# A change to a kernel

A Trainium2 kernel in raw Bass. Each change is traced through the code before it is run; then its result is given, and at the end why.

## The inputs

The reference program's inputs, by name, type and shape:

~~~text
x: float32 [8, 256, 256]
ctx_1024: float32 [8, 256, 256]
mask_BxS2_bf1: bool [8, 256]
L0_attn_w_cq: float32 [256, 96]
L0_attn_g_qnorm: float32 [96]
L0_attn_w_dq_nope: float32 [96, 512]
L0_attn_w_dq_rope: float32 [96, 1024]
L0_attn_w_ckv: float32 [256, 32]
L0_attn_g_kvnorm: float32 [32]
L0_attn_w_dk_nope: float32 [32, 512]
L0_attn_w_dv: float32 [32, 512]
L0_attn_w_krope: float32 [256, 64]
L0_attn_w_imp: float32 [256, 1]
L0_attn_w_selk: float32 [256, 1536]
L0_attn_w_selv: float32 [256, 512]
L0_attn_w_wink: float32 [256, 1536]
L0_attn_w_winv: float32 [256, 512]
L0_attn_w_gate: float32 [256, 3]
L0_attn_w_proj: float32 [512, 256]
L0_xattn_Wq: float32 [256, 256]
L0_xattn_bq: float32 [256]
L0_xattn_Wk: float32 [256, 256]
L0_xattn_bk: float32 [256]
L0_xattn_Wv: float32 [256, 256]
L0_xattn_bv: float32 [256]
L0_xattn_Wo: float32 [256, 256]
L0_xattn_bo: float32 [256]
L0_ffn_W1: float32 [8, 256, 1024]
L0_ffn_b1: float32 [8, 1024]
L0_ffn_W2: float32 [8, 1024, 256]
L0_ffn_b2: float32 [8, 256]
L0_ffn_Wr: float32 [256, 8]
L0_ffn_br: float32 [8]
~~~

## The kernel

This version passes the check below. Parts that the changes do not touch are left out, as marked.

~~~python
from contextlib import ExitStack
import numpy as np
import concourse.bass as bass
from concourse import mybir
F32 = mybir.dt.float32
F32R = mybir.dt.float32r
BF16 = mybir.dt.bfloat16
U8 = mybir.dt.uint8
ALU = mybir.AluOpType
ACT = mybir.ActivationFunctionType
AX = mybir.AxisListType.X
P = 128
NB, T, C = 8, 256, 256
NT = T // P
NC = C // P
# ... lines 16 to 18 left out
HW = NH * HD
QL, KL = 96, 32
KEEP = 64
# ... lines 22 to 25 left out
NE, HID = 8, 1024
NTOK = NB * T
TILES = NTOK // P
NHT = HID // P
# ... lines 30 to 32 left out
CH = 512
NCH = NTOK // CH
# ... lines 35 to 52 left out
PR_SLOTS = 4
# ... lines 54 to 56 left out
def prime(eng, sems):
    for s in sems:
        eng.sem_inc(s, PRIMED)
class Signal:
    def __init__(self, sem, per, base=0):
        self.sem, self.per, self.base = sem, per, base
    def at(self, i, k):
        return i * self.per + (k + self.base)
class BankPlan:
    def __init__(self, full, free):
        self.full, self.free = full, free
        self.place, self.count, self.ahead = {}, {}, {}
    def add(self, name, bank, ahead=False):
# ... lines 70 to 73 left out
    def bank(self, name):
# ... lines 75 to 88 left out
    def __init__(self, sem, per=0, i=0):
        self.sem, self.per, self.i, self.n = sem, per, i, 0
# ... lines 91 to 109 left out
        for half in range(2):
            if h >= HEAD_START:
                plan.add(("s", h, half), f"S{2 * (h % 2) + half}")
        for half in range(2):
# ... lines 114 to 142 left out
        for half in range(2):
# ... lines 144 to 147 left out
def placed(nc, ctx, name, shape, dt=F32):
    gap = -(-(-nc.sbuf_base // 32) * 32) % LINE
    if gap:
        ctx.enter_context(nc.sbuf_tensor(f"{name}_gap", [P, gap // 4], F32))
    return ctx.enter_context(nc.sbuf_tensor(name, shape, dt))
class Shared:
    def __init__(self, nc, ctx):
        base = -(-nc.sbuf_base // 32) * 32
        ctx.enter_context(nc.sbuf_tensor("arena", [P, 30208], F32))
        def put(name, at, shape, dt=F32):
# ... lines 158 to 172 left out
        self.w_raw = put("w_raw", 40960, [P, 4, 1024])
        self.w_hi0 = put("w_hi0", 57344, [P, 4, 1024], F32R)
        self.w_lo0 = put("w_lo0", 86016, [P, 4, 1024], F32R)
        self.mix_hi = put("mix_hi", 73728, [P, 3, 512], F32R)
        self.mix_lo = put("mix_lo", 79872, [P, 3, 512], F32R)
        self.turned = put("turned", 73728, [NE, NTOK])
        self.b2 = put("b2_sb", 104128, [P, NE, NC])
        self.share = put("share", 32768, [P, 2, 1024])
# ... lines 181 to 184 left out
        self.mv = put("mv2", 103808, [P, TILES, 2])
        self.ve = put("ve2", 103936, [P, TILES])
        self.rstd = put("rstd2", 104000, [P, TILES])
        self.half = put("half2", 104064, [P, TILES])
        self.x2 = put("x2", 104448, [P, TILES, C])
        def sb(name, shape, dt=F32):
            return placed(nc, ctx, name, shape, dt)
# ... lines 192 to 199 left out
def attention_stage(nc, outer, block, sh, w):
    ctx = ExitStack()
    with ctx:
        def sb(name, shape, dt=F32):
            return placed(nc, ctx, name, shape, dt)
        def sem(name):
            return outer.enter_context(nc.semaphore(name))
        BANKS = ("S0", "S1", "S2", "S3", "T0", "T1", "O", "X")
        pst = {b: ctx.enter_context(nc.psum_tensor(f"ps_{b}", [P, 512], F32)) for b in BANKS}
# ... lines 209 to 214 left out
        for name, bank in ((("x2T", 0, 0), "S2"), (("x2T", 0, 1), "S3"), (("x2T", 1, 0), "X"), (("x2T", 1, 1), "T1"),
                           (("x2T", 2, 0), "X"), (("x2T", 2, 1), "T1"), *((("route", j), "X") for j in range(EARLY))):
# ... lines 217 to 301 left out
        def rot_part(k, n):
            if k < 3:
                at = NT * T + k * (HW // PR_SLOTS)
                part = pr[0:n, :, at:at + HW // PR_SLOTS]
# ... lines 306 to 313 left out
        mv = sb("mv", [P, NT, 2])
        ve = sb("ve", [P, NT])
        rstd = sb("rstd", [P, NT])
# ... lines 317 to 367 left out
        UNITS = [("kw", 0), ("kw", 1), ("q", 0), ("q", 1), ("ks", 0)]
# ... lines 369 to 382 left out
        def _(sp):
# ... lines 384 to 419 left out
            def move(i, u, part):
                kind, half = UNITS[u]
                for j in range(STRIPS):
                    dst = slice(HD * part, HD * part + HD)
                    heads_ = slice(4 * j + 2 * half, 4 * j + 2 * half + 2)
                    to = kT[dst, heads_, KEEP:KEEP + T] if kind == "kw" else qT[dst, heads_, :]
# ... lines 426 to 438 left out
            def turn(i, load_x):
                sp.wait_ge(ctx_turned.sem, ctx_turned.at(i, 1))
                sp.sem_inc(s_pass, 1)
                sp.wait_ge(m_used.sem, m_used.at(i, 1))
                sp.sem_inc(s_pass, 1)
                load_ctx(i, 1)
                moves(i + 1)
                if load_x:
                    sp.wait_ge(plan.full_sem("xsel"), plan.after("xsel", i + 1))
                    sp.sem_inc(s_pass, 1)
                    sp.wait_ge(xres_sb.sem, xres_sb.at(i + 1, 1))
                    sp.sem_inc(s_pass, 1)
# ... lines 451 to 460 left out
            sp.dma_start(sh.w_raw[:, 0:2, :], w["W1"].rearrange("e (c p) h -> e p c h", p=P)[0]).then_inc(s_raw0, 16)
# ... lines 462 to 466 left out
        def _(pool):
# ... lines 468 to 491 left out
            def front(i):
# ... lines 493 to 495 left out
                pool.tensor_tensor(rs[:, :], ss[:, :], halves[:, :], ALU.pow).then_inc(rms_sb.sem, 1)
                def rope_sums(u):
                    rows_, n = unit_rows(u)
# ... lines 499 to 508 left out
                    pool.tensor_tensor(x1_, r[0], r[2], ALU.subtract).then_inc(rope_out.sem, 1)
# ... lines 510 to 516 left out
                    for g in range(2):
                        half = slice(2 * g, 2 * g + 2)
# ... lines 519 to 526 left out
            def normalise(i, h):
                pool.wait_ge(rden_sb.sem, rden_sb.at(i, h + 1))
                for n, (half, off, width, m, q, br) in enumerate(SEG):
                    p_ = pr[:, h % PR_SLOTS, SEG_AT[n]:SEG_AT[n] + width]
                    last = pool.tensor_tensor(p_, p_, rden[:, h % 2, n:n + 1].to_broadcast([P, width]),
                                              ALU.mult)
                last.then_inc(prob_sb.sem, 1)
# ... lines 534 to 544 left out
            def cross(i, following):
                pool.wait_ge(var_sb.sem, var_sb.at(i, 1))
                pool.tensor_tensor(rstd[:, :], ve[:, :], halves[:, 0:NT], ALU.pow).then_inc(rstd_sb.sem, 1)
# ... lines 548 to 599 left out
        def _(act):
            act.dma_start(w_kw[:, 0, :, :], w["wink"][0:P]).then_inc(w_mid_in, 16)
            act.dma_start(w_kw[:, 1, :, :], w["wink"][P:C]).then_inc(w_mid_in, 16)
# ... lines 603 to 614 left out
            def front(i):
                def nope(u):
                    rows_, n = unit_rows(u)
# ... lines 618 to 636 left out
                if i == 0:
                    act.wait_ge(s_absorb, 1)
                    act.copy(w_q[:, 3, :], pst["S0"][0:QL, :]).then_inc(s_absorbed, 1)
# ... lines 640 to 660 left out
                act.copy(xres[:, :, :], xin[:, :, :]).then_inc(xres_sb.sem, 1)
# ... lines 662 to 679 left out
            def heads_out(i, name, g):
                act.wait_ge(pv_done.sem, pv_done.at(i, NH + 8 * g + 8 if name == "ox" else 4 * g + 4))
                act.copy(oT[:, g, :], ps((name, g))[:, 0:T]).then_inc(plan.free_sem((name, g)), 1)
# ... lines 683 to 716 left out
            def cross(i, following):
# ... lines 718 to 731 left out
                act.sem_inc(plan.free_sem("qx"), 1)
# ... lines 733 to 744 left out
                def turn_probs_x(h):
# ... lines 746 to 751 left out
                    act.copy(pTx[:, h % PT_SLOTS, :], pst[turns.bank(f)][:, :]).then_inc(turns.free_sem(f), 1)
# ... lines 753 to 767 left out
            def split_high(piece):
                act.copy(sh.w_hi0[:, piece, :], sh.w_raw[:, piece, :]).then_inc(s_split0_hi, 1)
# ... lines 770 to 778 left out
            def expert_front():
                def high(j, c):
                    f = ("x2T", j, c)
                    act.wait_ge(late.full_sem(f), late.after(f, 0))
                    act.copy(sh.x_hi[:, c, CH * j:CH * j + CH], pst[late.bank(f)][:, :]).then_inc(s_hi, 1)
# ... lines 784 to 811 left out
        def _(dve):
            dve.memset(pst["T1"][:, :], 0.0).then_inc(s_wide, 1)
# ... lines 814 to 830 left out
            def front(i):
                c = Chain(s_front, FRONT_STEPS, i)
                def rope_products(u, k):
                    rows_, n = unit_rows(u)
# ... lines 835 to 862 left out
                    if (u, k) == (4, 1):
                        dve.wait_ge(sel_b.sem, sel_b.at(i, 1))
                        dve.sem_inc(plan.free_sem(f), 1)
# ... lines 866 to 872 left out
                def beaten_by(t):
                    dve.tensor_scalar(cmp1[:, t, :], srow[:, :], scol[:, t:t + 1], 0.0, ALU.is_gt, ALU.add,
                                      accum_out=above[:, t:t + 1]).then_inc(c.step(), 1)
                    dve.scalar_tensor_tensor(cmp2[:, t, :], srow[:, :], scol[:, t:t + 1], tie[:, t, :],
                                             ALU.is_equal, ALU.mult, accum_out=level[:, t:t + 1]).then_inc(c.step(), 1)
                dve.wait_ge(x_turned.sem, x_turned.at(i, 1))
                dve.tensor_copy(xT[:, :, :], pst["O"][:, :].rearrange("p (c t) -> p c t", c=NC)).then_inc(xT_done.sem, 1)
# ... lines 880 to 895 left out
                dve.tensor_scalar(ss[:, 0:2], ss[:, 0:2], 1.0 / QL, RMS_EPS, ALU.mult, ALU.add).then_inc(c.step(), 1)
# ... lines 897 to 910 left out
                dve.tensor_scalar(gl[:, 6:7], gl[:, 6:7], -1.0 / T, None, ALU.mult).then_inc(gate_max.sem, 1)
# ... lines 912 to 914 left out
                for n, (v, f) in enumerate(((xa, cos), (xa, sin), (xb, sin), (xb, cos))):
                    dve.scalar_tensor_tensor(ktmp[:, n, :, :], v, 1.0 / NH, f, ALU.mult, ALU.mult).then_inc(c.step(), 1)
                dve.wait_ge(c.sem, c.value())
                dve.tensor_tensor(k1r[:, :, HD:2 * HD], ktmp[:, 0], ktmp[:, 2], ALU.subtract).then_inc(c.step(), 1)
                dve.tensor_tensor(k1r[:, :, 2 * HD:3 * HD], ktmp[:, 1], ktmp[:, 3], ALU.add).then_inc(c.step(), 1)
                dve.wait_ge(rms_sb.sem, rms_sb.at(i, 1))
                for t in range(NT):
                    dve.scalar_tensor_tensor(lat[:, t, :], pa[:, t, 0:QL], rs[:, t:t + 1], g_q[:, :],
                                             ALU.mult, ALU.mult).then_inc(c.step(), 1)
                    dve.scalar_tensor_tensor(k1r[:, t, 3 * HD:P], pa[:, t, QL:QL + KL],
                                             rs[:, 2 + t:3 + t], g_kv[:, :], ALU.mult, ALU.mult).then_inc(c.step(), 1)
                dve.wait_ge(c.sem, c.value())
                dve.sem_inc(lat_sb.sem, 1)
# ... lines 928 to 960 left out
                for t in range(NT):
                    dve.tensor_scalar(pick[:, t, :], count[:, :], pos[:, t:t + 1], sel[:, t:t + 1],
                                      ALU.is_equal, ALU.mult).then_inc(c.step(), 1)
                dve.wait_ge(c.sem, c.value())
                dve.sem_inc(pick_sb.sem, 1)
# ... lines 966 to 988 left out
            def scores(i, h):
                if h >= 2 or not first_row(i):
                    dve.wait_ge(exp_done.sem, exp_done.at(i, h - 1))
                for n, (half, off, width, m, q, br) in enumerate(SEG):
                    f = ("s", h, half)
                    if n in (0, 3):
                        dve.wait_ge(plan.full_sem(f), plan.after(f, i))
                        dve.sem_inc(s_pass, 1)
# ... lines 997 to 1037 left out
            def variance(c):
                dve.wait_ge(c.sem, c.value())
                dve.sem_inc(s_pass, 1)
                for t in range(NT):
                    dve.bn_aggr(mv[:, t, :], st[:, t, 0:6]).then_inc(c.step(), 1)
# ... lines 1043 to 1045 left out
            def normalise(i, k, done):
                dve.wait_ge(rstd_sb.sem, rstd_sb.at(i, k))
                for t in range(NT):
                    dst = x1[:, t, :] if k == 1 else sh.x2[:, NT * i + t, :]
                    last = dve.tensor_scalar(dst, x1[:, t, :], mv[:, t, 0:1], rstd[:, t:t + 1],
                                             ALU.subtract, ALU.mult)
                last.then_inc(done.sem, 1)
            def cross(i, following):
# ... lines 1054 to 1061 left out
                dve.tensor_scalar(fill, mrow[:, :], 1.0, -MASK_FILL / X_SCALE,
                                  ALU.subtract, ALU.mult).then_inc(c.step(), 1)
                dve.tensor_copy(mrowf[:, :], mrow[:, :]).then_inc(c.step(), 1)
                dve.wait_ge(c.sem, c.value())
                dve.sem_inc(m_used.sem, 1)
# ... lines 1067 to 1081 left out
                def scores_x(h):
# ... lines 1083 to 1085 left out
                    dve.sem_inc(s_pass, 1)
# ... lines 1087 to 1092 left out
                def turn_probs_x(h):
# ... lines 1094 to 1099 left out
                    dve.tensor_copy(pTx[:, h % PT_SLOTS, :], pst[turns.bank(f)][:, :]).then_inc(turns.free_sem(f), 1)
# ... lines 1101 to 1161 left out
        def _(pe):
# ... lines 1163 to 1181 left out
            def product(i, name, m, n, lhs, rhs):
                pe.wait_ge(plan.free_sem(name), plan.before(name, i))
                ks = len(lhs)
                for k in range(ks):
                    last = mm(ps(name)[0:m, 0:n], lhs[k], rhs[k], k == 0, k == ks - 1)
                last.then_inc(plan.full_sem(name), 1)
# ... lines 1188 to 1198 left out
            def front(i):
                def turn_selected():
                    rows_, n = unit_rows(4)
                    pe.wait_ge(sel_nope.sem, sel_nope.at(i, 1))
                    for g in range(2):
# ... lines 1204 to 1206 left out
                        pe.sem_inc(s_pass, 1)
# ... lines 1208 to 1337 left out
            def head_step(i, k):
# ... lines 1339 to 1349 left out
                def values(h0):
# ... lines 1351 to 1356 left out
                    if h0 % 4 + QUAD == 4 and plan.bank(("o", g)) == "X":
                        pe.sem_inc(plan.full_sem(("o", g)), 1)
# ... lines 1359 to 1551 left out
    last = NB - 1
# ... lines 1553 to 1556 left out
def expert_stage(nc, outer, block, sh, ends, w, shares, out):
    ctx = outer
    if True:
        def sb(name, shape, dt=F32):
            return placed(nc, ctx, name, shape, dt)
        def sem(name):
            return ctx.enter_context(nc.semaphore(name))
        BANKS = ("H0", "H1", "H2", "H3", "Y0", "Y1", "Y2", "Y3")
        pst = {b: ctx.enter_context(nc.psum_tensor(f"ps_{b}", [P, 512], F32)) for b in BANKS}
        TT = CH // P
        TILES2 = 2 * TT
        NQ = NHT // 2
        STEPS = 2 * NE
        QUADS = STEPS * NQ
        DENSE = 2 * NQ
        RING = 2
        MIX = 3
# ... lines 1574 to 1576 left out
        for c in range(NC):
            pre.add(("x2T", c), f"Y{c}")
        pre.add("scores", "Y2")
        pre.add("route", "Y3")
        x2, x_hi, x_lo, w_raw, ident = sh.x2, sh.x_hi, sh.x_lo, sh.w_raw, sh.ident
        scT, b1, b2 = sh.turned, sh.b1, sh.b2
        w_hi, w_lo, mix_hi, mix_lo = sh.w_hi0, sh.w_lo0, sh.mix_hi, sh.mix_lo
        h_sb = sb("h_sb", [P, 4, CH])
        h_hi = sb("h_hi", [P, RING, 4, CH], F32R)
        h_lo = sb("h_lo", [P, RING, 4, CH], F32R)
        dif_hi = sb("dif_hi", [P, 2, 4, CH], F32R)
        dif_lo = sb("dif_lo", [P, 2, 4, CH], F32R)
        mix = sb("mix", [P, MIX, CH])
# ... lines 1590 to 1596 stand in the diff
        s_const = sem("consts2")
        s_hi = sem("x_hi_last")
        s_dve = sem("dve_chain2")
        s_exp = sem("route_exp")
        s_exp_in = sem("route_exp_in")
        s_rt = sem("route_done")
# ... lines 1603 to 1614 stand in the diff
            return g // DENSE, g // NQ % 2, g % NQ
# ... lines 1616 to 1622 stand in the diff
            return 4 * g + n
        def y_bank(g, b):
            return 4 * g + b + 1
        def slice_after(g):
            e, q = (g - NQ - 2) // DENSE, (g - NQ - 2) % DENSE
            return (e + 1, q) if g >= NQ + 2 and q < NQ and e + 1 < NE else None
        def slices(e, q):
            return (MIX * (NQ * (e - 1) + q + 1))
        def turned_bank(group):
            return ("H1", "H3", "H1", "H3", "H0", "H1", "H2", "H3")[group]
        def quarters(tensor):
            return tensor[:, 0:2, :].rearrange("p c (m h) -> p (c m) h", m=2)
        w1_v = w["W1"].rearrange("e (c p) h -> e p c h", p=P)
        w2_v = w["W2"].rearrange("e (t p) d -> e p t d", p=P)
        def given_up(eng, bank):
            eng.wait_ge(*ends.banks[bank])
        @block.sync
        def _(sp):
            prime(sp, [*pre.full.values(), *pre.free.values()])
            def load(e):
                sp.dma_start(w_raw[:, 0:2, :], w1_v[e]).then_inc(raw_in, 16)
                sp.dma_start(w_raw[:, 2:4, :].rearrange("p a (b d) -> p (a b) d", d=C), w2_v[e]).then_inc(raw_in, 16)
            sp.wait_ge(ends.split_lo, 4)
            load(1)
            sp.dma_start(b2[:, :, :], w["b2"]).then_inc(s_b2, 16)
            def load_share(s):
                sp.dma_start(share[:, s % 2, :], shares[s // 2, 2 * CH * (s % 2):2 * CH * (s % 2) + 2 * CH].partition_broadcast(P)
# ... lines 1650 to 1655 left out
            for e in range(1, NE):
                for s in (2 * e, 2 * e + 1):
                    sp.wait_ge(y_read, 4 * (s - 1))
                    load_share(s)
                if e + 1 < NE:
# ... lines 1661 to 1673 stand in the diff
            pool.memset(lower8[:, :, :], 1.0).then_inc(c.step(), 1)
            pool.memset(half[:, :], -0.5).then_inc(c.step(), 1)
            pool.wait_ge(c.sem, c.value())
            pool.affine_select(out=lower8[:, :, :], in_=lower8[:, :, :], compare_op=ALU.is_gt, fill=0.0,
                               base=0, pattern=[[1, NE], [-1, NE]], channel_multiplier=0).then_inc(c.step(), 1)
            def rstds(j):
                tiles = slice(TT * j, TT * j + TT)
                pool.wait_ge(s_var, j + 1)
                pool.tensor_tensor(rstd[:, tiles], ve[:, tiles], half[:, tiles], ALU.pow).then_inc(s_rstd, 1)
            def low_slice(e, q):
                pool.wait_ge(w_high, slices(e, q))
                cols, rows_ = slice(P * q, P * q + P), slice(C * q, C * q + C)
                pool.tensor_tensor(quarters(w_lo)[:, :, cols], quarters(w_raw)[:, :, cols],
                                   quarters(w_hi)[:, :, cols].bitcast(F32), ALU.subtract).then_inc(w_low, 1)
                pool.tensor_tensor(mix_lo[:, :, cols], mix[:, :, cols], mix_hi[:, :, cols].bitcast(F32),
                                   ALU.subtract).then_inc(w_low, 1)
                pool.tensor_tensor(w_lo[:, 2:4, rows_], w_raw[:, 2:4, rows_], w_hi[:, 2:4, rows_].bitcast(F32),
                                   ALU.subtract).then_inc(w_low, 1)
            for g in range(QUADS):
                for k in range(4):
                    pool.wait_ge(rect_sb, tiles_of(g, k + 1))
                    pool.tensor_tensor(h_lo[:, g % RING, k, :], h_sb[:, k, :], h_hi[:, g % RING, k, :].bitcast(F32),
                                       ALU.subtract).then_inc(low_sb, 1)
                if slice_after(g):
# ... lines 1698 to 1707 stand in the diff
                if g == 1:
                    for c in range(NC):
                        f = ("x2T", c)
                        act.wait_ge(pre.full_sem(f), pre.after(f, 0))
                        act.copy(x_hi[:, c, CH * LAST_ROWS:NTOK], pst[pre.bank(f)][:, :]).then_inc(s_hi, 1)
                if g == 1:
                    act.wait_ge(pre.full_sem("scores"), pre.after("scores", 0))
                    act.copy(scT[:, CH * LAST_ROWS:NTOK], pst["Y2"][0:NE, :]).then_inc(pre.free_sem("scores"), 1)
                if g == 3:
                    act.wait_ge(s_exp_in, 1)
# ... lines 1718 to 1723 stand in the diff
                if k == 0 and g >= RING:
                    act.wait_ge(y_part, y_bank(g - RING, 3))
                act.activation(h_hi[:, g % RING, k, :], src, ACT.Relu, bias=bias)
                act.activation(h_sb[:, k, :], src, ACT.Relu, bias=bias).then_inc(rect_sb, 1)
            for g in range(DENSE):
                for k in range(4):
                    act.wait_ge(full[k], g + 1)
                    if g:
# ... lines 1732 to 1745 stand in the diff
            def last_rows():
                for cc in range(NC):
                    f = ("x2T", cc)
                    dve.wait_ge(s_hi, cc + 1)
                    dve.tensor_tensor(x_lo[:, cc, CH * LAST_ROWS:NTOK], pst[pre.bank(f)][:, :],
                                      x_hi[:, cc, CH * LAST_ROWS:NTOK].bitcast(F32), ALU.subtract
# ... lines 1752 to 1754 left out
            def pair(k, a):
                return sm(k)[:, :, :].unsqueeze(3 if a else 2).to_broadcast([P, TILES, NE, NE])
            def route():
                dve.wait_ge(pre.full_sem("route"), pre.after("route", 0))
                ins = dve.tensor_tensor(sm(0), pst["Y3"][:, 0:TILES * NE].rearrange("p (t e) -> p t e", e=NE),
                                        sh.b_r[:, :].unsqueeze(1).to_broadcast([P, TILES, NE]), ALU.add)
# ... lines 1761 to 1767 left out
                dve.tensor_tensor(v[1], v[1], lower8[:, :, :].unsqueeze(1).to_broadcast([P, TILES, NE, NE]),
                                  ALU.mult).then_inc(c.step(), 1)
# ... lines 1770 to 1774 left out
                dve.scalar_tensor_tensor(small[:, 4, :], small[:, 3, :], 2.0, small[:, 0, :],
                                         ALU.is_lt, ALU.mult).then_inc(c.step(), 1)
                dve.wait_ge(c.sem, c.value())
                dve.tensor_reduce(small[:, 5, 0:TILES], sm(4), AX, ALU.max).then_inc(c.step(), 1)
                dve.wait_ge(c.sem, c.value())
                dve.tensor_tensor(sm(1), sm(4), small[:, 5, 0:TILES].unsqueeze(2).to_broadcast([P, TILES, NE]),
                                  ALU.subtract).then_inc(s_exp_in, 1)
                dve.wait_ge(s_exp, 1)
                dve.tensor_reduce(small[:, 5, 0:TILES], sm(2), AX, ALU.add).then_inc(c.step(), 1)
                dve.wait_ge(c.sem, c.value())
                dve.reciprocal(small[:, 5, TILES:2 * TILES], small[:, 5, 0:TILES]).then_inc(c.step(), 1)
                dve.wait_ge(c.sem, c.value())
                dve.tensor_tensor(sm(0), sm(2),
                                  small[:, 5, TILES:2 * TILES].unsqueeze(2).to_broadcast([P, TILES, NE]),
                                  ALU.mult).then_inc(c.step(), 1)
# ... lines 1790 to 1793 left out
            def variances(tiles):
                for t in tiles:
                    dve.bn_stats(st[:, t, :], x2[:, t, :]).then_inc(c.step(), 1)
                dve.wait_ge(c.sem, c.value())
                for t in tiles:
                    dve.bn_aggr(mv[:, t, :], st[:, t, :]).then_inc(c.step(), 1)
                dve.wait_ge(c.sem, c.value())
                a, b = tiles[0], tiles[-1] + 1
                dve.tensor_scalar(ve[:, a:b], mv[:, a:b, 1:2].rearrange("p t o -> p (t o)"), LN_EPS, None,
                                  ALU.add).then_inc(s_var, 1)
            def normalise(tiles, turn_):
                dve.wait_ge(s_rstd, turn_ + 1)
                for t in tiles:
                    ins = dve.tensor_scalar(x2[:, t, :], x2[:, t, :], mv[:, t, 0:1], rstd[:, t:t + 1],
                                            ALU.subtract, ALU.mult)
                ins.then_inc(s_out_sb, 1)
# ... lines 1810 to 1847 stand in the diff
                dve.wait_ge(c.sem, c.value())
            def differences(p, which):
                xh, xl = x_hi[:, :, :].bitcast(F32), x_lo[:, :, :].bitcast(F32)
                n1, n2 = (slice(2 * CH * p + CH * n, 2 * CH * p + CH * n + CH) for n in range(2))
                d = [mix[:, n, :] for n in range(3)]
                def split(n, src):
                    ready()
                    dve.tensor_copy(dif_hi[:, p, n, :], src).then_inc(c.step(), 1)
                    ready()
                    dve.tensor_tensor(dif_lo[:, p, n, :], src, dif_hi[:, p, n, :].bitcast(F32), ALU.subtract
                                      ).then_inc(dif_done, 1)
                if which == 0:
                    difference(d[0], xh[:, 0, n2], xh[:, 0, n1])
                    difference(d[1], xl[:, 0, n2], xl[:, 0, n1])
# ... lines 1862 to 1868 left out
                else:
                    difference(d[2], xh[:, 1, n1], d[1])
                    ready()
                    difference(d[2], d[2], xl[:, 1, n1], ALU.add)
                    split(3, d[2])
                    difference(d[0], xh[:, 1, n2], xh[:, 0, n2])
                    difference(d[1], xl[:, 1, n2], xl[:, 0, n2])
                    ready()
                    difference(d[0], d[0], d[1], ALU.add)
                    split(2, d[0])
                    dve.wait_ge(dif_done, 4 * p + 4)
            def mixed_weights(e):
                dve.wait_ge(raw_in, 32 * e)
                ready()
                a11, a21, a12, a22 = (quarters(w_raw)[:, n, :] for n in range(4))
                difference(mix[:, 0, :], a21, a22, ALU.add)
                difference(mix[:, 2, :], a11, a21)
# ... lines 1886 to 1923 stand in the diff
                    hidden_sums(g)
                if g == 0:
                    last_rows()
                if g == 1:
                    route()
                if g == 2:
# ... lines 1930 to 1942 stand in the diff
                    add_turned(0)
                    add_turned(1)
                    dve.wait_ge(turn_read, 4)
                    variances(range(0, TT))
                if g == QUADS - 2:
                    add_turned(2)
                    add_turned(3)
# ... lines 1950 to 1984 stand in the diff
                return pe.matmul(out_, lhsT, rhs, start=start, stop=stop)
            def split_terms(hi, lo):
                (a_hi, b_hi), (a_lo, b_lo) = hi, lo
                return ((a_hi, b_hi), (a_hi, b_lo), (a_lo, b_hi))
            def router():
                tok = slice(CH * LAST_ROWS, NTOK)
# ... lines 1991 to 1995 left out
                for n, (a, b) in enumerate(terms):
                    last = mm(pst["Y2"][0:NE, :], a, b, n == 0, n == len(terms) - 1)
# ... lines 1998 to 2018 left out
            def passes(bank, pieces):
# ... lines 2020 to 2022 left out
                last.then_inc(full[bank], 1)
            def hidden_dense(g):
# ... lines 2025 to 2027 left out
                for k in range(4):
# ... lines 2029 to 2034 left out
                    row = slice(CH * (k // 2) + P * q, CH * (k // 2) + P * q + P)
                    tok = slice(CH * (2 * p + k % 2), CH * (2 * p + k % 2) + CH)
                    passes(k, [((w_hi[:, c, row], x_hi[:, c, tok]), (w_lo[:, c, row], x_lo[:, c, tok]))
                               for c in range(NC)])
            def hidden(g):
                e, p, q = quad(g)
                if p == 0:
                    pe.wait_ge(w_low, slices(e, q))
                if g in (DENSE, DENSE + NQ):
                    pe.wait_ge(dif_done, 4 * p + 4)
# ... lines 2045 to 2051 stand in the diff
                s1, s2, s3 = ((mix_hi[:, n, cols], mix_lo[:, n, cols]) for n in range(3))
                b11, b21 = ((x_hi[:, c, n1], x_lo[:, c, n1]) for c in range(NC))
                b22 = (x_hi[:, 1, n2], x_lo[:, 1, n2])
                t1, t2, t3, t4 = ((dif_hi[:, p, n, :], dif_lo[:, p, n, :]) for n in range(4))
                def product(bank, a, b):
                    passes(bank, [((a[0], b[0]), (a[1], b[1]))])
                product(0, a11, b11)
                product(2, s1, t1)
                if g > QUADS - 3:
                    pe.wait_ge(turn_read, 4 * (g - QUADS + 3))
                product(1, a12, b21)
# ... lines 2063 to 2072 stand in the diff
                for g in gs:
                    e, p, q = quad(g)
                    col = slice(C * q + P * o, C * q + P * o + P)
                    for m in range(2):
                        terms += split_terms((w_hi[:, 2 + m, col], h_hi[:, g % RING, 2 * m + n, :]),
                                             (w_lo[:, 2 + m, col], h_lo[:, g % RING, 2 * m + n, :]))
                q0, q1 = quad(gs[0])[2], quad(gs[-1])[2]
                for k, (x, y) in enumerate(terms):
                    last = mm(pst[f"Y{b}"][:, :], x, y, q0 == 0 and k == 0, q1 == NQ - 1 and k == len(terms) - 1)
                last.then_inc(y_part, 1)
            def outputs(gs, banks=range(4)):
                s, q = gs[0] // NQ, gs[0] % NQ
# ... lines 2085 to 2087 left out
                for b in banks:
                    if q == 0 and s == 0:
                        bank_given_back(b)
                    elif q == 0:
                        pe.wait_ge(y_read, 4 * (s - 1) + b + 1)
                    output(gs, b)
            def turned_shares():
                pe.wait_ge(s_rt, 1)
                pe.wait_ge(rect_sb, tiles_of(3, 4))
                pe.transpose(pst["H3"][:, 0:P], rt[:, :, :].rearrange("p e t -> p (e t)"), ident[:, :]).then_inc(rt_full, 1)
# ... lines 2098 to 2113 left out
            for g in range(3, DENSE):
# ... lines 2115 to 2118 left out
            for g in range(DENSE, QUADS - 3):
                hidden(g)
                outputs([g - 1])
            for g in (QUADS - 3, QUADS - 2):
# ... lines 2123 to 2129 stand in the diff
            hidden(QUADS - 1)
            last = [QUADS - 1]
# ... lines 2132 to 2142 stand in the diff
    with ExitStack() as ctx:
        shared = Shared(nc, ctx)
        block = ctx.enter_context(nc.Block())
        ends = attention_stage(nc, ctx, block, shared, w)
        shares = nc.dram_tensor("shares", (NE, NTOK), F32).ap()
        expert_stage(nc, ctx, block, shared, ends, w, shares, out)
def _layouts(a):
    def heads(x, parts):
        return x.reshape(x.shape[0], NH, parts, HD).transpose(0, 2, 1, 3).reshape(x.shape[0], parts, HW)
    def strips(x, parts):
        return x.reshape(x.shape[0], NH, parts, HD)[:, STRIP_HEADS].transpose(0, 2, 1, 3).reshape(x.shape[0], parts, HW)
# ... lines 2154 to 2158 left out
    at, xa, ff = "L0_attn_w_", "L0_xattn_", "L0_ffn_"
# ... lines 2160 to 2190 left out
~~~

## The check

Each version is built for the chip and then run in the instruction-level simulator with its race detector on. The run must end, and the outputs must be finite and agree with the reference within bounds. A version can fail by a data race, a semaphore race, a deadlock, NaN or inf, wrong values, a read of memory that it has not written, or a refusal by the build. The simulator fills memory that was never written with NaN and refuses most reads of bytes that still belong to an earlier tile. The race detector takes semaphore waits and drains, with what follows from them, as order. Queue order serves between TensorE's matmuls and transposes, except in the row-tile case below; on another engine it does not order a compute instruction's write after an earlier compute instruction's read, whatever the distance. It also counts as data races, when nothing orders them, two engines on one PSUM bank and 32-partition quadrant, reads included; two matmuls from different row tiles of one tiling mode into one bank and quadrant; and two Pool instructions in which different Q7 cores both read or both write the same 16 partitions, the cores being counted from each operand's start partition. A wait on an engine's compute instruction covers its earlier compute instructions. Most reads of SBUF or PSUM bytes last written under another tensor's name are refused, padding included.

## Change 1, to the kernel above

~~~diff
--- before.py
+++ after.py
@@ -1590,7 +1590,6 @@
         part = sb("part", [P, 3, CH])
         small = part[:, 1:3, :].rearrange("p k n -> p (k n)")[:, 0:6 * TILES * NE].rearrange("p (k n) -> p k n", k=6)
         rt_turned = part[:, 0, 0:P]
-        scaled = sb("scaled", [P, 2, CH])
         total = sb("total", [P, NC, NTOK])
         share = sh.share
         lower8, rt, half, st, mv, ve, rstd = sh.lower8, sh.rt, sh.half, sh.st, sh.mv, sh.ve, sh.rstd
@@ -1603,12 +1602,13 @@
         s_b2 = sem("b2_in")
         s_var, s_rstd, s_out_sb, s_out = sem("var2"), sem("rstd2_done"), sem("out_sb"), sem("out_dma")
         raw_in = sem("raw_in")
+        s_mixed, s_scaled = sem("weights_mixed"), sem("outputs_scaled")
         w_high, w_low = sem("weights_high2"), sem("weights_low2")
         dif_done = sem("differences_done")
         full = [sem(f"hidden_full_{b}") for b in "abcd"]
         part_out, sum_out = sem("part_out"), sem("sum_out")
         rect_sb, low_sb = sem("rectified_sb"), sem("rectified_low")
-        y_part, y_read, total_done = sem("y_part"), sem("y_read"), sem("total_done")
+        y_part, y_read = sem("y_part"), sem("y_read")
         rt_full, rt_out, s_kept, share_in = sem("rt_full"), sem("rt_out"), sem("shares_kept"), [sem(f"share_in_{n}") for n in range(2)]
         turn_full, turn_read = sem("total_turned"), sem("turned_read")
         def quad(g):
@@ -1616,7 +1616,7 @@
         def twice(g, n):
             return g + 1 if g < DENSE else DENSE + 2 * (g - DENSE) + n
         def parts(g, n):
-            return 2 * (g - DENSE) + n
+            return g - DENSE + n
         def sums_of(g, n):
             return 7 * (g - DENSE) + n
         def tiles_of(g, n):
@@ -1661,13 +1661,13 @@
                     sp.wait_ge(w_low, slices(e, NQ - 1))
                     load(e + 1)
             out_v = out.rearrange("b t c -> (b t) c").rearrange("(n p) c -> p n c", p=P)
-            for j in range(2):
+            for j in range(NCH - 1):
                 sp.wait_ge(s_out_sb, j + 1)
                 sp.dma_start(out_v[:, TT * j:TT * j + TT, :], x2[:, TT * j:TT * j + TT, :]).then_inc(s_out, 16)
-            for tt in range(TILES2):
-                sp.wait_ge(s_out_sb, 2 + tt + 1)
-                sp.dma_start(out_v[:, TILES2 + tt, :], x2[:, TILES2 + tt, :]).then_inc(s_out, 16)
-            sp.wait_ge(s_out, 16 * (2 + TILES2))
+            for tt in range(TT):
+                sp.wait_ge(s_out_sb, NCH + tt)
+                sp.dma_start(out_v[:, TILES - TT + tt, :], x2[:, TILES - TT + tt, :]).then_inc(s_out, 16)
+            sp.wait_ge(s_out, 16 * (NCH - 1 + TT))
         @block.gpsimd
         def _(pool):
             c = Chain(s_const)
@@ -1698,10 +1698,8 @@
                     low_slice(*slice_after(g))
                 if g >= QUADS - 2:
                     rstds(g - QUADS + 2)
-            for tt in range(TILES2):
-                t = TILES2 + tt
-                pool.wait_ge(s_var, 2 + tt + 1)
-                pool.tensor_tensor(rstd[:, t:t + 1], ve[:, t:t + 1], half[:, t:t + 1], ALU.pow).then_inc(s_rstd, 1)
+            rstds(2)
+            rstds(3)
         @block.scalar
         def _(act):
             def opening(g):
@@ -1718,6 +1716,13 @@
                     act.activation(small[:, 2, :], small[:, 1, :], ACT.Exp).then_inc(s_exp, 1)
                     act.wait_ge(rt_full, 1)
                     act.copy(rt_turned, pst["H3"][:, 0:P]).then_inc(rt_out, 1)
+            def high_slice(e, q):
+                act.wait_ge(s_mixed, e)
+                act.wait_ge(y_part, y_bank(DENSE * (e - 1) + NQ + q, 3))
+                cols, rows_ = slice(P * q, P * q + P), slice(C * q, C * q + C)
+                act.copy(quarters(w_hi)[:, :, cols], quarters(w_raw)[:, :, cols]).then_inc(w_high, 1)
+                act.copy(mix_hi[:, :, cols], mix[:, :, cols]).then_inc(w_high, 1)
+                act.copy(w_hi[:, 2:4, rows_], w_raw[:, 2:4, rows_]).then_inc(w_high, 1)
             def rectify(g, k, src):
                 e, p, q = quad(g)
                 bias = b1[:, e, q + NQ * (k // 2):q + NQ * (k // 2) + 1]
@@ -1732,14 +1737,16 @@
                         act.wait_ge(low_sb, tiles_of(g - 1, k + 1))
                     rectify(g, k, pst[f"H{k}"][:, :])
                 opening(g)
+                if slice_after(g):
+                    high_slice(*slice_after(g))
             for g in range(DENSE, QUADS):
                 act.wait_ge(full[0], twice(g, 1))
                 act.copy(part[:, 0, :], pst["H0"][:, :]).then_inc(part_out, 1)
-                act.wait_ge(full[2], twice(g, 1))
-                act.copy(part[:, 1, :], pst["H2"][:, :]).then_inc(part_out, 1)
                 for k in range(4):
-                    act.wait_ge(sum_out, sums_of(g, (1, 5, 6, 7)[k]))
+                    act.wait_ge(sum_out, sums_of(g, (1, 6, 5, 7)[k]))
                     rectify(g, k, h_sb[:, k, :])
+                if slice_after(g):
+                    high_slice(*slice_after(g))
         @block.vector
         def _(dve):
             c = Chain(s_dve)
@@ -1810,38 +1817,27 @@
             def output(s, b):
                 e, n, o = s // 2, b // 2, b % 2
                 at = 2 * CH * (s % 2) + CH * n
-                to = total[:, o, at:at + CH] if e == 0 else scaled[:, o, :]
+                to = total[:, o, at:at + CH]
+                bank, by = pst[f"Y{b}"][:, :], share[:, s % 2, CH * n:CH * n + CH]
                 dve.wait_ge(y_part, y_bank(NQ * s + NQ - 1, b))
-                return dve.scalar_tensor_tensor(to, pst[f"Y{b}"][:, :], b2[:, e, o:o + 1],
-                                                share[:, s % 2, CH * n:CH * n + CH], ALU.add, ALU.mult)
-            def output_pair(s, n):
-                e, at = s // 2, 2 * CH * (s % 2) + CH * n
-                if n:
-                    dve.wait_ge(total_done, 4 * s + 2)
-                for o in range(NC):
-                    output(s, 2 * n + o).then_inc(y_read, 1)
-                for o in range(NC):
-                    dve.wait_ge(y_read, 4 * s + 2 * n + o + 1)
-                    if e == 0:
-                        dve.sem_inc(total_done, 1)
-                    else:
-                        dve.tensor_tensor(total[:, o, at:at + CH], total[:, o, at:at + CH], scaled[:, o, :], ALU.add
-                                          ).then_inc(total_done, 1)
+                if e == 0:
+                    dve.scalar_tensor_tensor(to, bank, b2[:, e, o:o + 1], by, ALU.add, ALU.mult).then_inc(y_read, 1)
+                    return
+                dve.scalar_tensor_tensor(bank, bank, b2[:, e, o:o + 1], by, ALU.add, ALU.mult).then_inc(s_scaled, 1)
+                dve.wait_ge(s_scaled, 4 * (s - 2) + b + 1)
+                dve.tensor_tensor(to, bank, to, ALU.add).then_inc(y_read, 1)
             def outputs(s):
                 if s == 0:
                     dve.wait_ge(s_b2, 16)
                 else:
-                    dve.wait_ge(total_done, 4 * s)
+                    dve.wait_ge(y_read, 4 * s)
                 dve.wait_ge(share_in[s % 2], 16 * (s // 2 + 1))
-                output_pair(s, 0)
-                output_pair(s, 1)
+                for b in range(4):
+                    output(s, b)
             def add_turned(group):
                 dve.wait_ge(turn_full, group + 1)
-                bank = turned_bank(group)
-                for tt in range(2):
-                    t = 2 * group + tt
-                    dve.tensor_tensor(x2[:, t, :], pst[bank][:, C * tt:C * tt + C], x2[:, t, :], ALU.add
-                                      ).then_inc(turn_read, 1)
+                two = x2[:, 2 * group:2 * group + 2, :].rearrange("p t c -> p (t c)")
+                dve.tensor_tensor(two, pst[turned_bank(group)][:, :], two, ALU.add).then_inc(turn_read, 2)
             def difference(out_, a, b, op=ALU.subtract):
                 return dve.tensor_tensor(out_, a, b, op).then_inc(c.step(), 1)
             def ready():
@@ -1886,38 +1882,32 @@
                 ready()
                 difference(mix[:, 1, :], mix[:, 0, :], a11)
                 ready()
-                difference(a21, a12, mix[:, 1, :])
-                ready()
-            def high_slice(e, q):
-                dve.wait_ge(y_part, y_bank(DENSE * (e - 1) + NQ + q, 3))
-                cols, rows_ = slice(P * q, P * q + P), slice(C * q, C * q + C)
-                dve.tensor_copy(quarters(w_hi)[:, :, cols], quarters(w_raw)[:, :, cols]).then_inc(w_high, 1)
-                dve.tensor_copy(mix_hi[:, :, cols], mix[:, :, cols]).then_inc(w_high, 1)
-                dve.tensor_copy(w_hi[:, 2:4, rows_], w_raw[:, 2:4, rows_]).then_inc(w_high, 1)
+                dve.tensor_tensor(a21, a12, mix[:, 1, :], ALU.subtract).then_inc(s_mixed, 1)
+                dve.wait_ge(s_mixed, e)
             def hidden_sums(g):
-                p1, p5, u = (part[:, n, :] for n in range(3))
+                p1, u = (part[:, n, :] for n in range(2))
                 c11, c12, c21, c22 = (h_sb[:, k, :] for k in range(4))
-                P1_P7, P2_P4, P5_P3, P6 = (pst[f"H{n}"][:, :] for n in range(4))
+                P1_P7, P2_P4, P5, P6_P3 = (pst[f"H{n}"][:, :] for n in range(4))
                 def sum_(out_, a, b):
                     dve.tensor_tensor(out_, a, b, ALU.add).then_inc(sum_out, 1)
                 dve.wait_ge(full[1], twice(g, 1))
                 dve.wait_ge(part_out, parts(g, 1))
                 dve.wait_ge(low_sb, tiles_of(g - 1, 1))
                 sum_(c11, P2_P4, p1)
-                dve.wait_ge(full[3], g + 1)
-                sum_(u, P6, p1)
+                dve.wait_ge(full[3], twice(g, 1))
+                sum_(u, P6_P3, p1)
                 dve.wait_ge(sum_out, sums_of(g, 2))
                 dve.wait_ge(full[0], twice(g, 2))
                 dve.wait_ge(low_sb, tiles_of(g - 1, 4))
                 sum_(c22, P1_P7, u)
-                dve.wait_ge(part_out, parts(g, 2))
-                sum_(u, u, p5)
-                dve.wait_ge(sum_out, sums_of(g, 4))
-                dve.wait_ge(full[2], twice(g, 2))
-                sum_(c12, P5_P3, u)
+                dve.wait_ge(full[2], g + 1)
+                sum_(u, P5, u)
                 dve.wait_ge(full[1], twice(g, 2))
                 sum_(c21, P2_P4, c22)
-                sum_(c22, c22, p5)
+                dve.wait_ge(sum_out, sums_of(g, 4))
+                dve.wait_ge(full[3], twice(g, 2))
+                sum_(c12, P6_P3, u)
+                sum_(c22, P5, c22)
             for g in range(QUADS):
                 e, p, q = quad(g)
                 if g >= DENSE:
@@ -1930,13 +1920,11 @@
                     dve.wait_ge(*ends.rows_done)
                     differences(0, 0)
                     differences(0, 1)
-                if g == 3:
+                if g == NQ + 1:
                     differences(1, 0)
                     differences(1, 1)
                 if g % DENSE == NQ + 1 and e + 1 < NE:
                     mixed_weights(e + 1)
-                if slice_after(g):
-                    high_slice(*slice_after(g))
                 if q == 0 and g:
                     outputs(g // NQ - 1)
                 if g == QUADS - 3:
@@ -1950,35 +1938,26 @@
                     dve.wait_ge(turn_read, TILES2)
                     variances(range(TT, TILES2))
                     normalise(range(0, TT), 0)
-            normalise(range(TT, TILES2), 1)
             last = STEPS - 1
-            dve.wait_ge(total_done, 4 * last)
+            dve.wait_ge(y_read, 4 * last)
             dve.wait_ge(share_in[1], 16 * NE)
-            output_pair(last, 0)
-            dve.wait_ge(total_done, 4 * last + 2)
-            output(last, 2).then_inc(y_read, 1)
-            dve.wait_ge(y_read, 4 * last + 3)
-            dve.tensor_tensor(total[:, 0, NTOK - CH:NTOK], total[:, 0, NTOK - CH:NTOK], scaled[:, 0, :], ALU.add
-                              ).then_inc(total_done, 1)
+            for b in range(3):
+                output(last, b)
             for group in (4, 5):
                 add_turned(group)
-            output(last, 3).then_inc(y_read, 1)
-            dve.wait_ge(y_read, 4 * last + 4)
-            dve.tensor_tensor(total[:, 1, NTOK - CH:NTOK], total[:, 1, NTOK - CH:NTOK], scaled[:, 1, :], ALU.add
-                              ).then_inc(total_done, 1)
-            for t in range(TILES2, TILES2 + TT):
-                dve.wait_ge(turn_read, t + 1)
-                variances([t])
-            for t in range(TILES2, TILES2 + TT):
-                normalise([t], 2 + t - TILES2)
+            output(last, 3)
+            dve.wait_ge(turn_read, TILES2 + TT)
+            variances(range(TILES2, TILES2 + TT))
+            normalise(range(TT, TILES2), 1)
             for group in (6, 7):
                 add_turned(group)
-            for t in range(TILES2 + TT, TILES):
-                dve.wait_ge(turn_read, t + 1)
-                variances([t])
-                if t > TILES2 + TT:
-                    normalise([t - 1], 2 + t - 1 - TILES2)
-            normalise([TILES - 1], 2 + TILES2 - 1)
+            dve.wait_ge(turn_read, TILES)
+            variances(range(TILES2 + TT, TILES))
+            normalise(range(TILES2, TILES2 + TT), 2)
+            dve.wait_ge(s_rstd, NCH)
+            for t in range(TILES - TT, TILES):
+                dve.tensor_scalar(x2[:, t, :], x2[:, t, :], mv[:, t, 0:1], rstd[:, t:t + 1],
+                                  ALU.subtract, ALU.mult).then_inc(s_out_sb, 1)
         @block.tensor
         def _(pe):
             def mm(out_, lhsT, rhs, start=True, stop=True):
@@ -2045,7 +2024,7 @@
                 if g == DENSE:
                     pe.wait_ge(rect_sb, tiles_of(g - 1, 4))
                 else:
-                    pe.wait_ge(sum_out, sums_of(g - 1, 6))
+                    pe.wait_ge(sum_out, sums_of(g - 1, 7))
                 cols = slice(P * q, P * q + P)
                 n1, n2 = (slice(CH * (2 * p + n), CH * (2 * p + n) + CH) for n in range(2))
                 a11, s4, a12, a22 = ((quarters(w_hi)[:, n, cols], quarters(w_lo)[:, n, cols]) for n in range(4))
@@ -2063,10 +2042,10 @@
                 product(3, s2, t2)
                 pe.wait_ge(part_out, parts(g, 1))
                 product(0, s3, t3)
-                pe.wait_ge(part_out, parts(g, 2))
-                product(2, s4, b22)
                 pe.wait_ge(sum_out, sums_of(g, 1))
                 product(1, a22, t4)
+                pe.wait_ge(sum_out, sums_of(g, 2))
+                product(3, s4, b22)
             def output(gs, b):
                 terms = []
                 n, o = b // 2, b % 2
@@ -2123,7 +2102,7 @@
                 hidden(g)
                 outputs([g - 1], range(2))
                 pe.wait_ge(sum_out, sums_of(g, 7))
-                pe.wait_ge(total_done, 4 * (STEPS - 1))
+                pe.wait_ge(y_read, 4 * (STEPS - 1))
                 for group in ((0, 1) if g == QUADS - 3 else (2, 3)):
                     turn_total(group)
                 outputs([g - 1], range(2, 4))
@@ -2132,11 +2111,11 @@
             outputs([QUADS - 2])
             outputs(last, range(3))
             pe.wait_ge(sum_out, sums_of(QUADS - 1, 7))
-            pe.wait_ge(total_done, 4 * (STEPS - 1) + 2)
+            pe.wait_ge(y_read, 4 * (STEPS - 1) + 2)
             for group in (4, 5):
                 turn_total(group)
             outputs(last, [3])
-            pe.wait_ge(total_done, 4 * STEPS)
+            pe.wait_ge(y_read, 4 * STEPS)
             for group in (6, 7):
                 turn_total(group)
 def build(nc, w, out):
~~~

### Trace

1. The diff, in order.
 - `scaled` is dropped. Semaphores `s_mixed` and `s_scaled` are added and `total_done` is removed. `parts` counts one copy per quad.
 - sync: the output DMAs become three groups of four tiles, then four single tiles.
 - Pool: single-tile rstd work becomes `rstds(2)` and `rstds(3)`.
 - ACT: gains `high_slice`, loses the H2 copy, and rectifies on sums (1,6,5,7).
 - DVE `output`: scales in place in bank Y, then adds into `total`. `add_turned` takes a whole bank.
 - DVE `mixed_weights`: signals `s_mixed`. `high_slice` leaves DVE.
 - DVE `hidden_sums`: P5 stays in H2, P3 goes to H3, `u` becomes `part[:,1]`, and the sums are reordered.
 - DVE: `differences(1, …)` moves from g=3 to g=5, and the tail is rewritten.
 - PE: P3 goes to bank 3, and its waits move to `sum_out` and `y_read`.

2. Constants: NHT=8, NQ=4, DENSE=8, STEPS=16, QUADS=64, TILES=16, TT=4, TILES2=8, NCH=4.

3. Output counts. `normalise` adds 1 to `s_out_sb` for turns 0, 1 and 2, giving 3. The last four tiles take it to 4..7. sync waits 1, 2, 3 and then `NCH + tt` = 4..7. The final wait is 16*7 for seven DMAs. These agree.

4. rstd counts. `s_var` rises at g=61 (tiles 0–3), at g=63 (4–7), then for 8–11 and 12–15, reaching 4. Pool waits 1..4 in `rstds(0..3)`. DVE waits `s_rstd` 1, 2, 3 and `NCH`=4, always after the matching `variances`. There is no cycle.

5. `output` on the Y banks. For s=2, b=0 the wait is `4 * (s - 2) + b + 1` = 1, the first `s_scaled` increment. For s=15, b=3 it is 56, the last of 14*4. The write is fp32 into PSUM, and each instruction has one PSUM tensor input, which the Trainium skill's PSUM page requires. Could PE overwrite the bank early? PE waits `y_read >= 4 * (s - 1) + b + 1`, and `y_read` is raised by the second instruction. `to` was written two steps earlier, and `dve.wait_ge(y_read, 4 * s)` covers that write. Closed.

6. `turn_total`. Groups 0–3 need `total` columns 0..1023, last written at s=14, which `y_read` 60 covers. Groups 4 and 5 need s=15, b=0 and 1: `y_read` 62. Groups 6 and 7 wait 64. DVE runs b=0..2, then groups 4 and 5, then b=3, while PE issues `outputs(last, range(3))`, turns 4 and 5, then `[3]`. The orders agree. Each `add_turned` adds 2, so 4, 8, 12 and 16 match the waits. `two` is 512 contiguous words, the same as the bank.

7. `high_slice` on ACT. At g=6, `slice_after` gives (1,0), and ACT waits `s_mixed >= 1` and `y_part >= y_bank(4,3)` = 20, which is the output of quad 4. PE issues that after `hidden(5)`, so there is no loop. PE needs slice (1,0) at `hidden(8)`. From e=2 on, the slice's columns of `mix_hi` were last read by PE before the output waited for. Could the next `mixed_weights` overwrite `mix` while ACT reads it? It waits `raw_in >= 32 * e`. Those loads follow `sp.wait_ge(w_low, slices(e, NQ - 1))`, and Pool's low slices wait on ACT's `w_high`. Closed.

8. `differences(1, …)` at g=5 precedes `mixed_weights(1)` in the same trip and ends on `dif_done` 8. PE needs that at g=12, so the move costs nothing.

9. H-bank counts. `full[2]` rises once per quad, so g+1 is right. `full[3]` rises twice and uses `twice`. For g=8 they read 9, then 9 and 10. P3 enters H3 after `sums_of(g, 2)`, where `u` has read P6. P4 enters H1 after sum 1. The next quad enters after sum 7, the last reader of H2. No bank conflict appears.

10. `u` now lies over `small` rows 0..3. ACT's exp is covered by `dve.wait_ge(s_exp, 1)`. DVE's own uses are covered by the `c` waits in `mixed_weights(1)` at g=5. `u` is written by sum 2 before anything reads it as `u`.

11. The sums in new order for g=8, `sum_out` values 1..7: c11=P2+p1; u=P6+p1; c22=P7+u; u=P5+u; c21=P4+c22; c12=P3+u; c22=P5+c22. ACT waits 1, 6, 5, 7 for k=0..3, which are c11, c12, c21, c22. Algebraically these match the old sums.

12. The waits between the sums. Sum 3 `sum_(c22, P1_P7, u)` has `sums_of(g, 2)` before it. Sum 5 `sum_(c21, P2_P4, c22)` reads the c22 that sum 3 wrote. What orders the two? Between them stand only `dve.wait_ge(full[2], g + 1)` and `dve.wait_ge(full[1], twice(g, 2))`. The removed order had `sums_of(g, 4)` ahead of both c12 and c21. The new one places it after c21.

13. Could `full[1]`'s second increment imply sum 3? It comes from `product(1, a22, t4)`, which of this quad's copies and sums waits for `part_out` and `sums_of(g, 1)` only. The `full[2]` increment comes from `product(2, s1, t1)`, issued earlier. No PE wait within the quad needs sum 3. At g=8 DVE may pass both waits with `sum_out` still at 2, so no semaphore covers the c22 write.

14. Does the DVE queue order it? The Trainium skill's VectorE page says the DRAIN does not make a same-engine read-after-write safe, and that a semaphore or one intervening DVE op removes the stale read. Sum 4 does intervene, so silicon may be right. The check, however, takes semaphore waits and drains as order. `mixed_weights` also waits with `ready()` where one op separates writer and reader: `mix[:, 0]`, then `mix[:, 2]`, then the read.

15. Sum 6 reads `u` from sum 4 and has its wait. Sums 4 and 7 rewrite in place what sums 3 and 5 read. Sum 7 follows `sums_of(g, 4)`, which does not cover sum 5's read of c22. That leaves a second, weaker doubt on the same buffer.

16. Weighing. Counts, banks and the handover to ACT close. The open place is c22: sum 3 writes it and sum 5 reads it on the Vector queue with no semaphore between, in every quad from 8 on. The likely first failure is a reported race on `h_sb`, slot 3. The remaining doubt is whether the intervening sum 4 counts as order.

Verdict before the run: it fails with a data race (chance of passing: 27 in 100).

### Result

The version failed with a data race.

~~~text
RaceCondition: Single-core race (core 0)
READ(h_sb) without proper synchronization with prior op WRITE(h_sb) which is DVE instruction #3246, but this READ is only synchronized with DVE instructions through #3245.
Prior Instruction I-17529 : DVE TensorTensor wait:S[rectified_low]>=32 out=[dt.float32@h_sb_set+1536:[[2048, 128], [1, 512]]] in=[dt.float32@ps_H0_set:[[512, 128], [1, 512]], dt.float32@part_set+512:[[1536, 128], [1, 512]]] op=AluOpType.add  update:S[sum_out]++1
Current Instruction I-17533 : DVE TensorTensor wait:S[hidden_full_b]>=10 out=[dt.float32@h_sb_set+1024:[[2048, 128], [1, 512]]] in=[dt.float32@ps_H1_set:[[512, 128], [1, 512]], dt.float32@h_sb_set+1536:[[2048, 128], [1, 512]]] op=AluOpType.add  update:S[sum_out]++1
~~~

## Trying a fix

Step 12 found it. I-17529 is sum 3 at g=8, waiting `rectified_low` 32, and writes c22 at `h_sb`+1536. I-17533 is sum 5, waiting `hidden_full_b` 10, and reads it. The existing `sums_of(g, 4)` wait must precede sum 5, where it still serves sum 6's `u`.

~~~diff
--- before.py
+++ after.py
@@ -1904,6 +1904,6 @@
                 sum_(u, P5, u)
                 dve.wait_ge(full[1], twice(g, 2))
+                dve.wait_ge(sum_out, sums_of(g, 4))
                 sum_(c21, P2_P4, c22)
-                dve.wait_ge(sum_out, sums_of(g, 4))
                 dve.wait_ge(full[3], twice(g, 2))
                 sum_(c12, P6_P3, u)
~~~

`sum_out` at 4 covers sums 3 and 4 before sum 5 reads c22, and still covers sum 6's read of `u` and sum 7's of c22. The increments awaited are all issued earlier on the Vector queue, so no cycle arises and no count changes. Sum 7's rewrite of c22 after sum 5's read resembles the passing version. The remaining risk is a fault elsewhere in the large change, in the tail or the in-place Y banks, that this race hid. Chance of passing: 82 in 100.

The patched version passed the check.

The run confirms that the moved wait closes this race; the patched version was not run on a chip. It is a cure, and slightly more than sum 5 needs. The try says the `sums_of(g, 4)` wait "must precede sum 5", but `sums_of(g, 3)` there would cover c22. A wait for `sums_of(g, 5)` before sum 7 would settle its rewrite of c22.

## Why change 1 failed

The rule comes from the check as printed: TensorE's matmuls and transposes aside, order means semaphore waits and drains, with what follows from them, so an operation that merely stands between writer and reader gives none. In the passing kernel the `sums_of(g, 4)` wait stood before c21 as well as c12.

The Trainium skill's VectorE page says the DRAIN does not make such a read safe, yet one intervening DVE operation removed the staleness measured on trn2. `sum_(u, P5, u)` intervenes, so harm there is unlikely.

The trace in hindsight. Steps 12 and 13 decided it and hold. One side point is false: step 4 puts the `s_var` rise for tiles 4–7 at g=63, but by the line numbers `variances(range(TT, TILES2))` stands under `if g == QUADS - 2:`, which is g=62. The counts in step 4 still hold.

Step 14's doubt is settled for the check: one intervening operation does not count as order. Step 15's doubt, sums 4 and 7 rewriting in place what sums 3 and 5 read, still stands in the patched version: no wait before sum 4 reaches sum 3, and `sums_of(g, 4)` does not reach sum 5. That version passed, as did the first kernel, where `sum_(c22, c22, p5)` directly followed the read of c22. The printed rule on writes after reads does not explain this.

Step 7's "PE issues that after `hidden(5)`" rested on the left-out body of `for g in range(3, DENSE)`. Step 10's cover for `small` rested partly on left-out lines of `route`.

To carry over. When dependent operations on one engine's queue, TensorE's aside, are reordered, recheck for each read that a drain or a semaphore wait before its new position covers the operation that wrote the operand, directly or by what follows from other waits.
